# A change to a kernel

A Trainium2 kernel in Tile. Each change is traced through the code before it is run; then its result is given, and at the end why.

## The inputs

From the reference program:

~~~python
kernel_name = 'mk_gnn_preln_d1_gnn_r8_954763'
_drawn_inputs = setup_inputs
def setup_inputs(seed: int=0):
    np.random.seed(seed)
    _w = jnp.asarray
    def _rec_inputs():
        import jax
        import jax.numpy as jnp
        _gk = jax.random.key(seed)
        x = -0.000202 + 1 * jax.random.normal(jax.random.fold_in(_gk, 1), (12500, 128), jnp.float32)
        src = jax.random.randint(jax.random.fold_in(_gk, 2), (400000,), 0, 12500, jnp.int32)
        dst = jax.random.randint(jax.random.fold_in(_gk, 3), (400000,), 0, 12500, jnp.int32)
        _o = jnp.argsort(dst, stable=True)
        src = src[_o]
        dst = dst[_o]
        return (x, src, dst)
    x, src, dst = _rec_inputs()
    def _L0_gnn_setup():
        import jax, jax.numpy as jnp
        import numpy as np
        N_NODES = 6250
        N_EDGES = 100000
        DIM = 128
        BN_EPS = 1e-05
        key = jax.random.key(seed)
        ks = jax.random.split(key, 12)
        d = DIM
        s = 1.0 / np.sqrt(d)
        x = jax.random.normal(ks[0], (N_NODES, d), dtype=jnp.float32)
        edge_index = jax.random.randint(ks[1], (2, N_EDGES), 0, N_NODES, dtype=jnp.int64)
        W_msg = jax.random.uniform(ks[2], (d, d), jnp.float32, -s, s)
        b_msg = jax.random.uniform(ks[3], (d,), jnp.float32, -s, s)
        sa = 1.0 / np.sqrt(2 * d)
        W_att = jax.random.uniform(ks[4], (2 * d, 1), jnp.float32, -sa, sa)
        b_att = jax.random.uniform(ks[5], (1,), jnp.float32, -sa, sa)
        W_ih = jax.random.uniform(ks[6], (3 * d, d), jnp.float32, -s, s)
        b_ih = jax.random.uniform(ks[7], (3 * d,), jnp.float32, -s, s)
        W_hh = jax.random.uniform(ks[8], (3 * d, d), jnp.float32, -s, s)
        b_hh = jax.random.uniform(ks[9], (3 * d,), jnp.float32, -s, s)
        gamma = jnp.ones((d,), jnp.float32)
        beta = jnp.zeros((d,), jnp.float32)
        return {'x': x, 'edge_index': edge_index, 'W_msg': W_msg, 'b_msg': b_msg, 'W_att': W_att, 'b_att': b_att, 'W_ih': W_ih, 'b_ih': b_ih, 'W_hh': W_hh, 'b_hh': b_hh, 'gamma': gamma, 'beta': beta}
    _L0_gnn_all = _L0_gnn_setup()
    _L0_gnn_in = {k: v for k, v in _L0_gnn_all.items() if k in ('W_msg', 'b_msg', 'W_att', 'b_att', 'W_ih', 'b_ih', 'W_hh', 'b_hh', 'gamma', 'beta')}
    del _L0_gnn_all
    return {'x': x, 'src': src, 'dst': dst, 'L0_gnn_W_msg': _L0_gnn_in['W_msg'], 'L0_gnn_b_msg': _L0_gnn_in['b_msg'], 'L0_gnn_W_att': _L0_gnn_in['W_att'], 'L0_gnn_b_att': _L0_gnn_in['b_att'], 'L0_gnn_W_ih': _L0_gnn_in['W_ih'], 'L0_gnn_b_ih': _L0_gnn_in['b_ih'], 'L0_gnn_W_hh': _L0_gnn_in['W_hh'], 'L0_gnn_b_hh': _L0_gnn_in['b_hh'], 'L0_gnn_gamma': _L0_gnn_in['gamma'], 'L0_gnn_beta': _L0_gnn_in['beta']}
def setup_inputs(seed=0):
    import zlib
    import numpy as np
    out = dict(_drawn_inputs(seed))
    spreads = {'L0_gnn_gamma': (1.0, 0.2), 'L0_gnn_beta': (0.0, 0.1)}
    factors = {'L0_gnn_b_ih': 4.688, 'L0_gnn_b_hh': 4.889}
    for name, (base, spread) in spreads.items():
        noise = np.random.default_rng([zlib.crc32(name.encode()), seed]).standard_normal(out[name].shape)
        drawn = base * np.exp(spread * noise) if base else spread * noise
        out[name] = jnp.asarray(drawn.astype(out[name].dtype))
    for name, factor in factors.items():
        out[name] = (out[name] * factor).astype(out[name].dtype)
    return out
~~~

## The kernel

This version passes the check below. Lines that stand in the diff are not repeated here, as marked.

~~~python
from contextlib import ExitStack
import concourse.bass as bass
import concourse.tile as tile
# ... lines 4 to 9 stand in the diff
PSUM = bass.MemoryType.PSUM
DRAM = bass.MemoryType.DRAM
N = 12500
# ... lines 13 to 38 stand in the diff
    ident = const.tile([P, P], F32, name="ident")
    nc.vector.tensor_scalar(ident, jp, 0.0, None, op0=OP.is_equal)
# ... lines 41 to 125 stand in the diff
            nb = len(bl)
            xt = lp.tile([P, 4, D], F32, name="xt")
            full = n // P
            nc.sync.dma_start(xt[:, 0:full, :],
                              x[n0:n0 + full * P, :].rearrange("(t p) d -> p t d", p=P))
            if n % P:
                nc.sync.dma_start(xt[:n % P, full, :], x[n0 + full * P:n0 + n, :])
            mv = lp.tile([P, 4, 2], F32, name="mv")
            for j, k in bl:
                st = lp.tile([P, 6], F32, name="st")
                nc.vector.bn_stats(st[:k], xt[:k, j, :])
                nc.vector.bn_aggr(mv[:k, j, :], st[:k])
            rstd = lp.tile([P, 4, 1], F32, name="rstd")
            nmr = lp.tile([P, 4, 1], F32, name="nmr")
            for j0, j1, k in ((0, full, P), (full, nb, n % P)):
                if j0 == j1:
                    continue
                r = rstd[:k, j0:j1, :]
                nc.vector.tensor_scalar(r, mv[:k, j0:j1, 1:2], LN_EPS, None, op0=OP.add)
                nc.scalar.activation(r, r, AF.Sqrt)
                nc.vector.reciprocal(r, r)
                nc.vector.scalar_tensor_tensor(nmr[:k, j0:j1, :], mv[:k, j0:j1, 0:1], -1.0, r,
                                               op0=OP.mult, op1=OP.mult)
            ht = lp.tile([P, 4, D], F32, name="ht")
            pt = lps.tile([P, G], F32, name="pt")
            for j, k in bl:
# ... lines 152 to 200 stand in the diff
        nc.vector.tensor_mul(a[:, 0:1], a[:, 0:1], gb[:, 0:1])
        nc.vector.tensor_mul(a[:, 1:2], mv[:, 0:1], a[:, 0:1])
        nc.vector.tensor_sub(a[:, 1:2], gb[:, 1:2], a[:, 1:2])
        for g in range(NG):
            n0, n = group(g)
            full = n // P
            xr = pool.tile([P, 4, D], F32, name="xr")
            nc.sync.dma_start(xr[:, 0:full, :],
                              x[n0:n0 + full * P, :].rearrange("(t p) d -> p t d", p=P))
# ... lines 210 to 221 stand in the diff
            nc.vector.tensor_add(xr[:, 0:full, :], pt[:, 0:full, :], xr[:, 0:full, :])
            nc.scalar.dma_start(out[n0:n0 + full * P, :].rearrange("(t p) d -> p t d", p=P),
                                xr[:, 0:full, :])
            if n % P:
# ... lines 226 to 277 stand in the diff
    with tc.If(rv < E):
        with tc.tile_pool(name="sl", bufs=2) as sp, \
                tc.tile_pool(name="slp", bufs=1, space=PSUM) as sps:
            zero = sp.tile([P, D], F32, name="zero", bufs=1)
            nc.vector.memset(zero, 0.0)
            for r0 in range(0, N + P, P):
                k = min(P, N + P - r0)
                nc.sync.dma_start(aggd[r0:r0 + k, :], zero[:k])
            before = sp.tile([P, P], F32, name="before", bufs=1)
            nc.vector.tensor_scalar(before, jp, 0.0, None, op0=OP.is_lt)
            dump = sp.tile([P, 1], F32, name="dump", bufs=1)
            nc.gpsimd.iota(dump, pattern=[[0, 1]], base=N, channel_multiplier=1,
                           allow_small_or_imprecise_dtypes=True)
            with tc.For_i(0, E, P) as e0:
                si = sp.tile([P, 1], I32, name="si")
                di = sp.tile([P, 1], I32, name="di")
                with nc.allow_non_contiguous_dma(reason="one index per partition"):
                    nc.sync.dma_start(si, src[bass.ds(e0, P)].rearrange("(p o) -> p o", o=1))
                    nc.sync.dma_start(di, dst[bass.ds(e0, P)].rearrange("(p o) -> p o", o=1))
                gs = sp.tile([P, TW], F32, name="gs")
                gd = sp.tile([P, TW], F32, name="gd")
                ga = sp.tile([P, D], F32, name="ga")
                for t, tab, i in ((gs, table, si), (gd, table, di), (ga, aggd, di)):
                    nc.gpsimd.indirect_dma_start(
                        out=t, out_offset=None, in_=tab,
                        in_offset=bass.IndirectOffsetOnAxis(ap=i[:, 0:1], axis=0))
                att = sp.tile([P, 1], F32, name="att")
                nc.scalar.activation(att, gs[:, D:D + 1], AF.Sigmoid, bias=gd[:, D + 1:D + 2])
                nc.vector.tensor_scalar(gs[:, 0:D], gs[:, 0:D], att, None, op0=OP.mult)
                df = sp.tile([P, 1], F32, name="df")
                nc.vector.tensor_copy(df, di)
                db = sp.tile([P, P], F32, name="db")
                nc.vector.tensor_copy(db, df.to_broadcast([P, P]))
                pd = sps.tile([P, P], F32, name="pd")
                nc.tensor.transpose(pd, db, ident)
                eq = sp.tile([P, P], F32, name="eq")
                nc.vector.tensor_scalar(eq, pd, df, None, op0=OP.is_equal)
                pm = sps.tile([P, D], F32, name="pms")
                nc.tensor.matmul(pm, eq, gs[:, 0:D], start=True, stop=True)
                nc.vector.tensor_add(ga, pm, ga)
                nf = sp.tile([P, 1], F32, name="nf")
                nc.vector.scalar_tensor_tensor(db, eq, 1.0, before, op0=OP.mult, op1=OP.mult,
                                               accum_out=nf)
                dd = sp.tile([P, 1], F32, name="ddi")
                nc.vector.tensor_scalar(nf, nf, 1.0, None, op0=OP.min)
                nc.vector.tensor_sub(dd, dump, df)
                nc.vector.tensor_mul(dd, dd, nf)
                wi = sp.tile([P, 1], I32, name="wi")
                nc.vector.tensor_add(wi, dd, df)
                nc.gpsimd.indirect_dma_start(
                    out=aggd, out_offset=bass.IndirectOffsetOnAxis(ap=wi[:, 0:1], axis=0),
                    in_=ga, in_offset=None)
        with tc.tile_pool(name="sg", bufs=2) as sp, \
                tc.tile_pool(name="sgp", bufs=1, space=PSUM) as sps:
            for g in range(NG):
                n0, n = group(g)
                at = sp.tile([P, 4, D], F32, name="at")
                pt = sps.tile([P, G], F32, name="ptr")
                for j, k in blocks(n):
                    nc.sync.dma_start(at[:k, j, :], aggd[n0 + j * P:n0 + j * P + k, :])
                    nc.tensor.transpose(pt[:, j * P:j * P + k], at[:k, j, :], ident[:k, :k])
                agg = sp.tile([P, G], F32, name="agg2")
                nc.vector.tensor_copy(agg[:, :n], pt[:, :n])
                gru(sp, sps, g, agg[:, :n])
            finish(sp, sps)
_INS = ["x", "src", "dst", "L0_gnn_W_msg", "L0_gnn_b_msg", "L0_gnn_W_att", "L0_gnn_b_att", "L0_gnn_W_ih",
        "L0_gnn_b_ih", "L0_gnn_W_hh", "L0_gnn_b_hh", "L0_gnn_gamma", "L0_gnn_beta"]
def kernel(**inputs):
    import numpy as _np
    import concourse.bacc as _bacc
    import concourse.tile as _tile
    from concourse.bass_utils import run_bass_kernel_spmd as _run
    nc = _bacc.Bacc("TRN2", target_bir_lowering=False, num_devices=1)
    arrays, args = {}, []
    for name in _INS:
# ... lines 353 to 358 stand in the diff
    r = _run(nc, [arrays], core_ids=[0])
    return r.results[0]["out_0"]
~~~

## The check

Each version is built for the chip and then run in the instruction-level simulator with its race detector on. The run must end, and the outputs must be finite and agree with the reference within bounds. A version can fail by a data race, a semaphore race, a deadlock, NaN or inf, wrong values, a read of memory that it has not written, or a refusal by the build. The simulator fills memory that was never written with NaN and refuses most reads of bytes that still belong to an earlier tile. Tile gives a tile its slot at its first write; tiles of one tag take their slots in the order in which the code first writes them, while other ready work may be reordered; a deadlock over slots is found when the kernel is built. The race detector takes semaphore waits and drains, with what follows from them, as order. Queue order serves between TensorE's matmuls and transposes, except in the row-tile case below; on another engine it does not order a compute instruction's write after an earlier compute instruction's read, whatever the distance. It also counts as data races, when nothing orders them, two engines on one PSUM bank and 32-partition quadrant, reads included; two matmuls from different row tiles of one tiling mode into one bank and quadrant; and two Pool instructions in which different Q7 cores both read or both write the same 16 partitions, the cores being counted from each operand's start partition. A wait on an engine's compute instruction covers its earlier compute instructions. Most reads of SBUF or PSUM bytes last written under another tensor's name are refused, padding included.

## Change 1, to the kernel above

~~~diff
--- before.py
+++ after.py
@@ -4,6 +4,7 @@
 from concourse import mybir
 from concourse._compat import with_exitstack
 F32 = mybir.dt.float32
+BF16 = mybir.dt.bfloat16
 I32 = mybir.dt.int32
 AF = mybir.ActivationFunctionType
 OP = mybir.AluOpType
@@ -13,26 +14,40 @@
 D = 128
 E = 400000
 P = 128
+NB = -(-N // P)
+NBF = N // P
+REM = N - NBF * P
 NCH = E // P
 G = 512
 NG = -(-N // G)
-W = 128
-TW = 132
+TW = 130
 LN_EPS = 1e-5
 BN_EPS = 1e-5
-PER = N / NCH
+PER = N // NCH
+XB = 44
+D0 = XB * P
+SL = 64
+NT0 = -(-(P // PER * XB + 47) // P)
+W = 96
+C0 = (D0 - W // 2) // PER
+T0 = C0 // P
+NT = NCH // P
+RT = NCH - NT * P
+HH = NB // 2
+NSTEP = 16
 def win0(c):
-    return min(max(int(PER) * c + 2 - W // 2, 0), N - W)
+    return min(max(PER * c + 2 - W // 2, D0), N - W)
 def rows(ap, offset, dims):
     return bass.AP(tensor=ap.tensor, offset=ap.offset + offset, ap=dims)
 @with_exitstack
 def gnn_kernel(ctx: ExitStack, tc: tile.TileContext, x, src, dst, w_msg, b_msg, w_att, b_att,
-               w_ih, b_ih, w_hh, b_hh, gamma, beta, out):
+               w_ih, b_ih, w_hh, b_hh, gamma, beta, pairs, out):
     nc = tc.nc
     const = ctx.enter_context(tc.tile_pool(name="const", bufs=1))
-    keep = ctx.enter_context(tc.tile_pool(name="keep", bufs=1))
     dram = ctx.enter_context(tc.tile_pool(name="dram", bufs=1, space=DRAM))
     table = dram.tile([N, TW], F32, name="table")
+    hTd = dram.tile([P, N], F32, name="hTd")
+    hnd = dram.tile([P, N], F32, name="hnd")
     aggd = dram.tile([N + P, D], F32, name="aggd")
     jp = const.tile([P, P], I32, name="jp")
     nc.gpsimd.iota(jp, pattern=[[1, P]], base=0, channel_multiplier=-1)
@@ -41,85 +56,127 @@
     iota_w = const.tile([P, W], F32, name="iota_w")
     nc.gpsimd.iota(iota_w, pattern=[[1, W]], base=0, channel_multiplier=0,
                    allow_small_or_imprecise_dtypes=True)
-    ones = const.tile([P, P], F32, name="ones")
-    nc.vector.memset(ones, 1.0)
+    ilo = const.tile([P, P, 2], BF16, name="ilo")
+    nc.gpsimd.iota(ilo, pattern=[[1, P], [0, 2]], base=1, channel_multiplier=0,
+                   allow_small_or_imprecise_dtypes=True)
+    ihi = const.tile([P, NB, 2], BF16, name="ihi")
+    nc.gpsimd.iota(ihi, pattern=[[P, NB], [0, 2]], base=0, channel_multiplier=0,
+                   allow_small_or_imprecise_dtypes=True)
+    onec = const.tile([P, 1], F32, name="onec")
+    nc.vector.memset(onec, 1.0)
     wcat = const.tile([P, TW], F32, name="wcat")
     bcat = const.tile([P, TW], F32, name="bcat")
-    nc.vector.memset(wcat, 0.0)
     nc.vector.memset(bcat, 0.0)
-    nc.sync.dma_start(wcat[:, 0:D], w_msg)
-    nc.sync.dma_start(wcat[:, D:D + 1], w_att[0:D, :])
-    nc.sync.dma_start(wcat[:, D + 1:D + 2], w_att[D:2 * D, :])
-    nc.sync.dma_start(bcat[:, 0:D], rows(b_msg, 0, [[0, P], [1, D]]))
-    nc.sync.dma_start(bcat[:, D + 1:D + 2], rows(b_att, 0, [[0, P], [1, 1]]))
-    batt = bcat[:, D + 1:D + 2]
+    nc.scalar.dma_start(wcat[:, 0:D], w_msg)
+    nc.scalar.dma_start(wcat[:, D:D + 1], w_att[0:D, :])
+    nc.scalar.dma_start(wcat[:, D + 1:D + 2], w_att[D:2 * D, :])
+    nc.scalar.dma_start(bcat[:, 0:D], rows(b_msg, 0, [[0, P], [1, D]]))
+    nc.scalar.dma_start(bcat[:, D:D + 1], rows(b_att, 0, [[0, P], [1, 1]]))
     wa2 = const.tile([P, P], F32, name="wa2")
     nc.vector.tensor_copy(wa2, wcat[:, D + 1:D + 2].to_broadcast([P, P]))
-    wraw = const.tile([P, 6, D], F32, name="wraw")
-    nc.scalar.dma_start(wraw[:, 0:3, :], w_ih.rearrange("(g p) d -> p g d", p=P))
-    nc.scalar.dma_start(wraw[:, 3:6, :], w_hh.rearrange("(g p) d -> p g d", p=P))
     braw = const.tile([P, 6], F32, name="braw")
     gb = const.tile([P, 2], F32, name="gb")
-    with nc.allow_non_contiguous_dma(reason="a few vectors"):
-        nc.scalar.dma_start(braw[:, 0:3], b_ih.rearrange("(g p) -> p g", p=P))
-        nc.scalar.dma_start(braw[:, 3:6], b_hh.rearrange("(g p) -> p g", p=P))
-        nc.scalar.dma_start(gb[:, 0:1], rows(gamma, 0, [[1, P], [1, 1]]))
-        nc.scalar.dma_start(gb[:, 1:2], rows(beta, 0, [[1, P], [1, 1]]))
     brz = const.tile([P, 2], F32, name="brz")
-    nc.vector.tensor_add(brz, braw[:, 0:2], braw[:, 3:5])
     wT = const.tile([P, 6, P], F32, name="wT")
-    hT = keep.tile([P, N], F32, name="hT")
-    hn = keep.tile([P, N], F32, name="hn")
-    dloc = keep.tile([P, NCH], F32, name="dloc")
-    sidx = keep.tile([P, NCH], I32, name="sidx")
-    stats = keep.tile([P, NG, 6], F32, name="stats")
-    cnt = keep.tile([P, 2], F32, name="cnt")
-    okay = keep.tile([1, 1], I32, name="okay")
+    stats = const.tile([P, NG, 6], F32, name="stats")
+    NCNT = XB // 4 + 1
+    cnt = const.tile([P, NCNT], F32, name="cnt")
+    okay = const.tile([1, 1], I32, name="okay")
+    tab = const.tile([P, NB, TW], F32, name="tab")
+    lh = const.tile([P, XB, 2, SL], BF16, name="lh")
+    dloc = const.tile([P, NCH - C0], F32, name="dloc")
+    sidx = const.tile([P, NCH - C0], I32, name="sidx")
     def group(g):
         return g * G, min(G, N - g * G)
     def blocks(n):
         return [(j, min(P, n - j * P)) for j in range(-(-n // P))]
-    with tc.tile_pool(name="edges", bufs=1) as ep, \
-            tc.tile_pool(name="eps", bufs=3, space=PSUM) as eps:
-        NT = NCH // P
-        RT = NCH - NT * P
-        with tc.tile_pool(name="wps", bufs=2, space=PSUM) as wps:
-            for i in range(6):
-                t = wps.tile([P, P], F32, name="t")
-                nc.tensor.transpose(t, wraw[:, i, :], ident)
-                nc.vector.tensor_copy(wT[:, i, :], t)
-        w0 = ep.tile([P, NCH], F32, name="w0")
-        nc.gpsimd.iota(w0, pattern=[[int(PER), NCH]], base=2 - W // 2, channel_multiplier=0,
+    with tc.tile_pool(name="edges", bufs=1) as ep, tc.tile_pool(name="ell", bufs=4) as lp4, \
+            tc.tile_pool(name="eps", bufs=2, space=PSUM) as eps, \
+            tc.tile_pool(name="ln", bufs=3) as lp, \
+            tc.tile_pool(name="lps", bufs=2, space=PSUM) as lps:
+        smp = ep.tile([P, NT0], I32, name="smp")
+        with nc.allow_non_contiguous_dma(reason="one in 128"):
+            nc.sync.dma_start(smp, rows(dst, 0, [[P, P], [P * P, NT0]]))
+        smf = ep.tile([P, NT0], F32, name="smf")
+        nc.vector.tensor_copy(smf, smp)
+        sbc = ep.tile([P, NT0 * P], F32, name="sbc")
+        for t0 in range(0, NT0, 4):
+            ps = eps.tile([P, 4 * P], F32, name="ps")
+            n = min(4, NT0 - t0)
+            for t in range(n):
+                nc.tensor.matmul(ps[:, t * P:(t + 1) * P],
+                                 smf[:, t0 + t:t0 + t + 1].to_broadcast([P, P]), ident,
+                                 start=True, stop=True)
+            nc.scalar.copy(sbc[:, t0 * P:(t0 + n) * P], ps[:, :n * P])
+        pcol = ep.tile([P, XB], F32, name="pcol")
+        nc.gpsimd.iota(pcol, pattern=[[P, XB]], base=0, channel_multiplier=1,
                        allow_small_or_imprecise_dtypes=True)
-        nc.vector.tensor_scalar(w0, w0, 0.0, float(N - W), op0=OP.max, op1=OP.min)
-        for name, e, eng in (("s", src, nc.sync), ("d", dst, nc.scalar)):
-            raw = ep.tile([P, NT + 1, P], I32, name=f"raw_{name}")
-            eng.dma_start(raw[:, 0:NT, :], rows(e, 0, [[P, P], [P * P, NT], [1, P]]))
-            eng.dma_start(raw[:RT, NT, :], rows(e, NT * P * P, [[P, RT], [1, P]]))
-            f = ep.tile([P, NT + 1, P], F32, name=f"f_{name}")
-            nc.vector.tensor_copy(f[:, 0:NT, :], raw[:, 0:NT, :])
-            nc.vector.tensor_copy(f[:RT, NT, :], raw[:RT, NT, :])
-            for t0 in range(0, NT + 1, 4):
-                ps = eps.tile([P, 4 * P], F32, name="ps")
-                n = 0
-                for t in range(t0, min(t0 + 4, NT + 1)):
-                    k = P if t < NT else RT
-                    nc.tensor.transpose(ps[:, n:n + k], f[:k, t, :], ident[:k, :k])
-                    n += k
-                c = slice(t0 * P, t0 * P + n)
-                if name == "s":
-                    nc.vector.tensor_copy(sidx[:, c], ps[:, :n])
-                else:
-                    nc.vector.tensor_sub(dloc[:, c], ps[:, :n], w0[:, c])
-        ge = ep.tile([P, NCH], F32, name="ge")
-        nc.vector.tensor_scalar(ge, dloc, 0.0, None, op0=OP.is_ge)
-        nc.vector.scalar_tensor_tensor(w0, dloc, float(W), ge, op0=OP.is_lt, op1=OP.mult,
-                                       accum_out=cnt[:, 0:1])
-        pc = eps.tile([P, 4 * P], F32, name="ps")
-        nc.tensor.matmul(pc[0:1, 0:1], cnt[:, 0:1], ones[:, 0:1], start=True, stop=True)
-        nc.vector.tensor_copy(okay, pc[0:1, 0:1])
-    with tc.tile_pool(name="ln", bufs=3) as lp, \
-            tc.tile_pool(name="lps", bufs=2, space=PSUM) as lps:
+        ones = ep.tile([P, P], F32, name="ones")
+        nc.vector.memset(ones, 1.0)
+        rowf = ep.tile([P, XB], F32, name="rowf")
+        rowi = ep.tile([P, XB], I32, name="rowi")
+        offf = ep.tile([P, XB], F32, name="offf")
+        offi = ep.tile([P, XB], I32, name="offi")
+        base = ep.tile([P, XB], F32, name="base")
+        nc.gpsimd.iota(base, pattern=[[P // PER, XB]], base=-16, channel_multiplier=0,
+                       allow_small_or_imprecise_dtypes=True)
+        nc.vector.tensor_scalar(base, base, -1.0, None, op0=OP.max)
+        for q0 in range(0, XB, 11):
+            q = slice(q0, min(q0 + 11, XB))
+            for b in range(q.start, q.stop):
+                k0, k1 = max(32 * b - 15, 0), 32 * b + 47
+                junk = lp4.tile([P, P], F32, name="junk")
+                nc.vector.scalar_tensor_tensor(junk[:, :k1 - k0], sbc[:, k0:k1], pcol[:, b:b + 1],
+                                               ones[:, :k1 - k0], op0=OP.is_lt, op1=OP.mult,
+                                               accum_out=rowf[:, b:b + 1])
+            nc.vector.tensor_add(rowf[:, q], rowf[:, q], base[:, q])
+            nc.vector.tensor_scalar(rowf[:, q], rowf[:, q], 0.0, None, op0=OP.max)
+            nc.vector.tensor_copy(rowi[:, q], rowf[:, q])
+            for b in range(q.start, q.stop):
+                rt = lp4.tile([P, P], I32, name="rt", bufs=12)
+                nc.gpsimd.indirect_dma_start(
+                    out=rt, out_offset=None, in_=dst.rearrange("(r c) -> r c", c=P),
+                    in_offset=bass.IndirectOffsetOnAxis(ap=rowi[:, b:b + 1], axis=0))
+                junk = lp4.tile([P, P], F32, name="junk")
+                nc.vector.scalar_tensor_tensor(junk, rt, pcol[:, b:b + 1], ones,
+                                               op0=OP.is_lt, op1=OP.mult,
+                                               accum_out=offf[:, b:b + 1])
+            nc.vector.scalar_tensor_tensor(offf[:, q], rowf[:, q], float(P), offf[:, q],
+                                           op0=OP.mult, op1=OP.add)
+            nc.vector.tensor_scalar(offf[:, q], offf[:, q], float(E - SL), 2.0,
+                                    op0=OP.min, op1=OP.mult)
+            nc.vector.tensor_copy(offi[:, q], offf[:, q])
+        stack = ep.tile([P, SL], F32, name="stack")
+        nc.vector.tensor_add(stack, ident[:, 0:SL], ident[:, SL:P])
+        diag = []
+        for i in range(2):
+            t = ep.tile([P, 4, 2, P], F32, name=f"diag{i}")
+            nc.vector.memset(t, 0.0)
+            diag.append(t)
+        for b0 in range(0, XB, 4):
+            raw = lp4.tile([P, 4, SL, 2], I32, name="raw")
+            for j in range(4):
+                nc.gpsimd.indirect_dma_start(
+                    out=raw[:, j, :, :].rearrange("p s t -> p (s t)"), out_offset=None, in_=pairs,
+                    in_offset=bass.IndirectOffsetOnAxis(ap=offi[:, b0 + j:b0 + j + 1], axis=0))
+            hit = lp4.tile([P, 4, SL], F32, name="hit")
+            nc.vector.scalar_tensor_tensor(
+                hit, raw[:, :, :, 1], 0.0, pcol[:, b0:b0 + 4, None].to_broadcast([P, 4, SL]),
+                op0=OP.add, op1=OP.is_equal, accum_out=cnt[:, b0 // 4:b0 // 4 + 1])
+            lo = lp4.tile([P, 4, SL], I32, name="lo")
+            nc.vector.tensor_scalar(lo, raw[:, :, :, 0], P - 1, None, op0=OP.bitwise_and)
+            dg = diag[b0 // 4 % 2]
+            for h in range(2):
+                r = slice(h * SL, (h + 1) * SL)
+                nc.vector.scalar_tensor_tensor(dg[r, :, 0, r], lo[r], 1.0, hit[r],
+                                               op0=OP.add, op1=OP.mult)
+                nc.vector.tensor_sub(dg[r, :, 1, r], raw[r, :, :, 0], lo[r])
+            ps = eps.tile([P, 4 * P], F32, name="ps")
+            for j in range(8):
+                nc.tensor.matmul(ps[:, j * SL:(j + 1) * SL], dg[:, j // 2, j % 2, :], stack,
+                                 start=True, stop=True)
+            nc.vector.tensor_copy(lh[:, b0:b0 + 4, :, :].rearrange("p b t s -> p (b t s)"), ps)
+        nc.vector.memset(tab[:, NBF, :], 0.0)
         for g in range(NG):
             n0, n = group(g)
             bl = blocks(n)
@@ -152,49 +209,102 @@
                 nc.scalar.activation(ht[:k, j, :], xt[:k, j, :], AF.Relu,
                                      bias=nmr[:k, j, :], scale=rstd[:k, j, :])
                 nc.tensor.transpose(pt[:, j * P:j * P + k], ht[:k, j, :], ident[:k, :k])
-            nc.scalar.copy(hT[:, n0:n0 + n], pt[:, :n])
-            tb = lp.tile([P, 4, TW], F32, name="tb")
+            hT = lp.tile([P, G], F32, name="hT")
+            nc.scalar.copy(hT[:, :n], pt[:, :n])
+            nc.scalar.dma_start(hTd[:, n0:n0 + n], hT[:, :n])
+            b0 = n0 // P
             for j0 in range(0, nb, 2):
                 pm = lps.tile([P, 2, TW], F32, name="pm")
                 for j, k in bl[j0:j0 + 2]:
-                    nc.tensor.matmul(pm[:k, j - j0, :], hT[:, n0 + j * P:n0 + j * P + k], wcat,
+                    nc.tensor.matmul(pm[:k, j - j0, :], hT[:, j * P:j * P + k], wcat,
                                      start=True, stop=True)
                 ks = [k for _, k in bl[j0:j0 + 2]]
                 if len(set(ks)) == 1:
-                    nc.vector.tensor_add(tb[:ks[0], j0:j0 + len(ks), :], pm[:ks[0], :len(ks), :],
+                    nc.vector.tensor_add(tab[:ks[0], b0 + j0:b0 + j0 + len(ks), :],
+                                         pm[:ks[0], :len(ks), :],
                                          bcat[:ks[0], None, :].to_broadcast([ks[0], len(ks), TW]))
                 else:
                     for j, k in bl[j0:j0 + 2]:
-                        nc.vector.tensor_add(tb[:k, j, :], pm[:k, j - j0, :], bcat[:k, :])
+                        nc.vector.tensor_add(tab[:k, b0 + j, :], pm[:k, j - j0, :], bcat[:k, :])
             nc.scalar.dma_start(table[n0:n0 + full * P, :].rearrange("(t p) d -> p t d", p=P),
-                                tb[:, 0:full, :])
+                                tab[:, b0:b0 + full, :])
             if n % P:
-                nc.scalar.dma_start(table[n0 + full * P:n0 + n, :], tb[:n % P, full, :])
+                nc.scalar.dma_start(table[n0 + full * P:n0 + n, :], tab[:n % P, b0 + full, :])
+        w0 = ep.tile([P, NCH - C0], F32, name="w0")
+        nc.gpsimd.iota(w0, pattern=[[PER, NCH - C0]], base=PER * C0 + 2 - W // 2,
+                       channel_multiplier=0, allow_small_or_imprecise_dtypes=True)
+        nc.vector.tensor_scalar(w0, w0, float(D0), float(N - W), op0=OP.max, op1=OP.min)
+        for name, e, eng in (("s", src, nc.sync), ("d", dst, nc.sync)):
+            nt = NT - T0
+            raw = ep.tile([P, nt + 1, P], I32, name="raw_e")
+            eng.dma_start(raw[:, 0:nt, :], rows(e, T0 * P * P, [[P, P], [P * P, nt], [1, P]]))
+            eng.dma_start(raw[:RT, nt, :], rows(e, NT * P * P, [[P, RT], [1, P]]))
+            f = ep.tile([P, nt + 1, P], F32, name="f_e")
+            nc.vector.tensor_copy(f[:, 0:nt, :], raw[:, 0:nt, :])
+            nc.vector.tensor_copy(f[:RT, nt, :], raw[:RT, nt, :])
+            for t0 in range(0, nt + 1, 4):
+                ps = eps.tile([P, 4 * P], F32, name="ps")
+                n = 0
+                for t in range(t0, min(t0 + 4, nt + 1)):
+                    k = P if t < nt else RT
+                    nc.tensor.transpose(ps[:, n:n + k], f[:k, t, :], ident[:k, :k])
+                    n += k
+                c = (T0 + t0) * P - C0
+                o = max(0, -c)
+                cs = slice(c + o, c + n)
+                if name == "s":
+                    nc.vector.tensor_copy(sidx[:, cs], ps[:, o:n])
+                else:
+                    nc.vector.tensor_sub(dloc[:, cs], ps[:, o:n], w0[:, cs])
+        ge = ep.tile([P, NCH - C0], F32, name="ge")
+        nc.vector.tensor_scalar(ge, dloc, 0.0, None, op0=OP.is_ge)
+        nc.vector.scalar_tensor_tensor(w0, dloc, float(W), ge, op0=OP.is_lt, op1=OP.mult,
+                                       accum_out=cnt[:, NCNT - 1:NCNT])
+        tot = ep.tile([P, 1], F32, name="tot")
+        nc.vector.tensor_reduce(tot, cnt, axis=mybir.AxisListType.X, op=OP.add)
+        pc = eps.tile([P, 4 * P], F32, name="ps")
+        nc.tensor.matmul(pc[0:1, 0:1], tot, onec, start=True, stop=True)
+        nc.vector.tensor_copy(okay, pc[0:1, 0:1])
+        wraw = ep.tile([P, 6, D], F32, name="wraw")
+        nc.scalar.dma_start(wraw[:, 0:3, :], w_ih.rearrange("(g p) d -> p g d", p=P))
+        nc.scalar.dma_start(wraw[:, 3:6, :], w_hh.rearrange("(g p) d -> p g d", p=P))
+        with nc.allow_non_contiguous_dma(reason="a few vectors"):
+            nc.scalar.dma_start(braw[:, 0:3], b_ih.rearrange("(g p) -> p g", p=P))
+            nc.scalar.dma_start(braw[:, 3:6], b_hh.rearrange("(g p) -> p g", p=P))
+            nc.scalar.dma_start(gb[:, 0:1], rows(gamma, 0, [[1, P], [1, 1]]))
+            nc.scalar.dma_start(gb[:, 1:2], rows(beta, 0, [[1, P], [1, 1]]))
+        nc.vector.tensor_add(brz, braw[:, 0:2], braw[:, 3:5])
+        for i in range(6):
+            t = eps.tile([P, 4 * P], F32, name="ps")
+            nc.tensor.transpose(t[:, :P], wraw[:, i, :], ident)
+            nc.vector.tensor_copy(wT[:, i, :], t[:, :P])
     def gru(pool, psum, g, agg):
         n0, n = group(g)
-        h = hT[:, n0:n0 + n]
-        ps = [psum.tile([P, G], F32, name=f"g{i}") for i in range(4)]
-        for i in range(2):
-            nc.tensor.matmul(ps[i][:, :n], wT[:, 3 + i, :], h, start=True, stop=False)
-            nc.tensor.matmul(ps[i][:, :n], wT[:, i, :], agg, start=False, stop=True)
-        nc.tensor.matmul(ps[3][:, :n], wT[:, 5, :], h, start=True, stop=True)
-        nc.tensor.matmul(ps[2][:, :n], wT[:, 2, :], agg, start=True, stop=True)
+        h = pool.tile([P, G], F32, name="gh")[:, :n]
+        nc.sync.dma_start(h, hTd[:, n0:n0 + n])
+        def gate(wi, wh):
+            ps = psum.tile([P, G], F32, name="gp")[:, :n]
+            if wh is not None:
+                nc.tensor.matmul(ps, wT[:, wh, :], h, start=True, stop=wi is None)
+            if wi is not None:
+                nc.tensor.matmul(ps, wT[:, wi, :], agg, start=wh is None, stop=True)
+            return ps
         r = pool.tile([P, G], F32, name="r")[:, :n]
         z = pool.tile([P, G], F32, name="z")[:, :n]
-        nc.scalar.activation(r, ps[0][:, :n], AF.Sigmoid, bias=brz[:, 0:1])
-        nc.scalar.activation(z, ps[1][:, :n], AF.Sigmoid, bias=brz[:, 1:2])
-        nc.vector.scalar_tensor_tensor(r, ps[3][:, :n], braw[:, 5:6], r, op0=OP.add, op1=OP.mult)
-        nc.vector.tensor_add(r, ps[2][:, :n], r)
+        nc.scalar.activation(r, gate(0, 3), AF.Sigmoid, bias=brz[:, 0:1])
+        nc.vector.scalar_tensor_tensor(r, gate(None, 5), braw[:, 5:6], r, op0=OP.add, op1=OP.mult)
+        nc.vector.tensor_add(r, gate(2, None), r)
         nc.scalar.activation(r, r, AF.Tanh, bias=braw[:, 2:3])
-        d = pool.tile([P, G], F32, name="dd")[:, :n]
-        nc.vector.tensor_sub(d, h, r)
-        nc.vector.tensor_mul(d, d, z)
-        nc.vector.tensor_add(hn[:, n0:n0 + n], d, r)
-        nc.vector.bn_stats(stats[:, g, :], hn[:, n0:n0 + n])
+        nc.scalar.activation(z, gate(1, 4), AF.Sigmoid, bias=brz[:, 1:2])
+        nc.vector.tensor_sub(h, h, r)
+        nc.vector.tensor_mul(h, h, z)
+        nc.vector.tensor_add(h, h, r)
+        nc.vector.bn_stats(stats[:, g, :], h)
+        nc.sync.dma_start(hnd[:, n0:n0 + n], h)
     def finish(pool, psum):
-        mv = pool.tile([P, 2], F32, name="bmv")
+        mv = pool.tile([P, 2], F32, name="bmv", bufs=1)
         nc.vector.bn_aggr(mv, stats)
-        a = pool.tile([P, 2], F32, name="ba")
+        a = pool.tile([P, 2], F32, name="ba", bufs=1)
         nc.vector.tensor_scalar(a[:, 0:1], mv[:, 1:2], BN_EPS, None, op0=OP.add)
         nc.scalar.activation(a[:, 0:1], a[:, 0:1], AF.Sqrt)
         nc.vector.reciprocal(a[:, 0:1], a[:, 0:1])
@@ -210,12 +320,8 @@
             if n % P:
                 nc.sync.dma_start(xr[:n % P, full, :], x[n0 + full * P:n0 + n, :])
             y = pool.tile([P, G], F32, name="y")
-            if g % 2:
-                nc.vector.tensor_scalar(y[:, :n], hn[:, n0:n0 + n], a[:, 0:1], a[:, 1:2],
-                                        op0=OP.mult, op1=OP.add)
-            else:
-                nc.scalar.activation(y[:, :n], hn[:, n0:n0 + n], AF.Identity,
-                                     bias=a[:, 1:2], scale=a[:, 0:1])
+            nc.sync.dma_start(y[:, :n], hnd[:, n0:n0 + n])
+            nc.scalar.activation(y[:, :n], y[:, :n], AF.Identity, bias=a[:, 1:2], scale=a[:, 0:1])
             pt = psum.tile([P, 4, P], F32, name="py")
             for j, k in blocks(n):
                 nc.tensor.transpose(pt[:k, j, :], y[:, j * P:j * P + k], ident)
@@ -226,52 +332,121 @@
                 k = n % P
                 nc.vector.tensor_add(xr[:k, full, :], pt[:k, full, :], xr[:k, full, :])
                 nc.scalar.dma_start(out[n0 + full * P:n0 + n, :], xr[:k, full, :])
-    with tc.tile_pool(name="main", bufs=3) as mp, tc.tile_pool(name="gath", bufs=16) as gp, \
-            tc.tile_pool(name="aps", bufs=3, space=PSUM) as aps, \
-            tc.tile_pool(name="gps", bufs=1, space=PSUM) as gps:
-        AW = G + W
-        a2 = {}
-        def load_a2(g):
-            n0 = g * G
-            n = min(AW, N - n0)
-            a2[g] = mp.tile([P, AW], F32, name="a2")
-            for q in range(0, n, G):
-                m = min(G, n - q)
-                pa = gps.tile([P, G], F32, name="pa")
-                nc.tensor.matmul(pa[:, :m], wa2, hT[:, n0 + q:n0 + q + m], start=True, stop=True)
-                nc.scalar.activation(a2[g][:, q:q + m], pa[:, :m], AF.Identity, bias=batt)
-        last = {}
-        for c in range(NCH):
-            for g in range(win0(c) // G, (win0(c) + W - 1) // G + 1):
-                last[g] = c
-        acc = {}
-        for c in range(NCH):
-            v = win0(c)
-            g0, g1 = v // G, (v + W - 1) // G
-            if g0 not in a2:
-                load_a2(g0)
-            gt = gp.tile([P, TW], F32, name="gt")
-            nc.gpsimd.indirect_dma_start(
-                out=gt, out_offset=None, in_=table,
-                in_offset=bass.IndirectOffsetOnAxis(ap=sidx[:, c:c + 1], axis=0))
-            sg = gp.tile([P, W], F32, name="sg")
-            nc.scalar.activation(sg, a2[g0][:, v - g0 * G:v - g0 * G + W], AF.Sigmoid,
-                                 bias=gt[:, D:D + 1])
-            nc.vector.scalar_tensor_tensor(sg, iota_w, dloc[:, c:c + 1], sg,
-                                           op0=OP.is_equal, op1=OP.mult)
-            for g in range(g0, g1 + 1):
-                lo, hi = max(v, g * G), min(v + W, g * G + G)
-                first = g not in acc
-                if first:
-                    acc[g] = aps.tile([P, G], F32, name="acc")
-                nc.tensor.matmul(acc[g][:, lo - g * G:hi - g * G], gt[:, 0:D], sg[:, lo - v:hi - v],
-                                 start=first, stop=last[g] == c, skip_group_check=True)
-            for g in (g0, g1) if g1 > g0 else (g0,):
-                if last[g] == c:
-                    n = group(g)[1]
-                    agg = mp.tile([P, G], F32, name="agg")
-                    nc.scalar.copy(agg[:, :n], acc[g][:, :n])
-                    gru(mp, gps, g, agg[:, :n])
+    with tc.tile_pool(name="main", bufs=1) as mp, tc.tile_pool(name="gath", bufs=8) as gp, \
+            tc.tile_pool(name="half", bufs=3) as hp, tc.tile_pool(name="hot", bufs=9) as op, \
+            tc.tile_pool(name="cps", bufs=1, space=PSUM) as cps, \
+            tc.tile_pool(name="gps", bufs=2, space=PSUM) as gps, \
+            tc.tile_pool(name="mps", bufs=1, space=PSUM) as mps:
+        def counted():
+            a2 = {}
+            hot = {}
+            att = {}
+            acc = {}
+            agg = {}
+            for k in range(2 * XB + 2):
+                for t in range(NSTEP):
+                    b, h = divmod(k, 2)
+                    if b < XB:
+                        if (h, t) == (0, 0):
+                            hb = mp.tile([P, P], F32, name="hb", bufs=2)
+                            nc.sync.dma_start(hb, hTd[:, b * P:(b + 1) * P])
+                            a2[b] = mps.tile([P, P], F32, name="a2d")
+                            nc.tensor.matmul(a2[b], wa2, hb, start=True, stop=True)
+                        if t == 0:
+                            att[k] = hp.tile([P, P // 4, HH, 4], F32, name="att")
+                        for i in range(HH * t // NSTEP, HH * (t + 1) // NSTEP):
+                            s = h * HH + i
+                            nc.scalar.activation(
+                                att[k][:, :, i, :], a2[b].rearrange("p (q f) -> p q f", f=4),
+                                AF.Sigmoid, bias=tab[:, s, D:D + 1])
+                    b, h = divmod(k - 2, 2)
+                    if b >= 0:
+                        if (h, t) == (0, 0):
+                            acc[b] = mps.tile([P, P], F32, name="dacc")
+                        for i in range(HH * t // NSTEP, HH * (t + 1) // NSTEP):
+                            s = h * HH + i
+                            nc.tensor.matmul(acc[b].rearrange("p (q f) -> p q f", f=4),
+                                             tab[:, s, 0:D], att[k - 2][:, :, i, :],
+                                             start=s == 0, stop=s == NB - 1)
+                        if (h, t) == (1, NSTEP - 1):
+                            g = b * P // G
+                            if g not in agg:
+                                agg[g] = mp.tile([P, G], F32, name="aggc")
+                            o = b * P - g * G
+                            nc.vector.tensor_copy(agg[g][:, o:o + P], acc[b])
+                            if o + P == G:
+                                gru(mp, mps, g, agg[g])
+                    b, h = divmod(k - 1, 2)
+                    if 0 <= b < XB:
+                        e, i0 = t % 2, t // 2 * 8
+                        if h == 0 and e == 0:
+                            ol = op.tile([P, 4, P, 2], BF16, name="ol")
+                            oh = op.tile([P, 4, NB, 2], BF16, name="oh")
+                            for o, io, j, n in ((ol, ilo, 0, P), (oh, ihi, 1, NB)):
+                                nc.vector.tensor_tensor(
+                                    o, io[:, None, :, :].to_broadcast([P, 4, n, 2]),
+                                    lh[:, b, j, i0:i0 + 8].rearrange("p (a o f) -> p a o f", a=4, o=1)
+                                    .to_broadcast([P, 4, n, 2]), op=OP.is_equal)
+                            hot[i0] = ol, oh
+                        ol, oh = hot[i0]
+                        r = slice(e * SL, e * SL + SL)
+                        c = cps.tile([P, 8, HH], F32, name=f"c{e}")
+                        for j in range(8):
+                            u, f = divmod(j, 2)
+                            nc.tensor.matmul(c[:, j, :], ol[r, u, :, f],
+                                             oh[r, u, h * HH:(h + 1) * HH, f], start=True, stop=True)
+                        q0 = (e * SL + i0) // 4
+                        av = att[k - 1][:, q0:q0 + 2]
+                        nc.vector.tensor_mul(av, c.rearrange("p (q f) s -> p q s f", q=2), av)
+                    yield
+        def gathered():
+            last = {}
+            for c in range(C0, NCH):
+                for g in range(win0(c) // G, (win0(c) + W - 1) // G + 1):
+                    last[g] = c
+            acc = {}
+            a2, s = None, -G
+            for c in range(C0, NCH):
+                v = win0(c)
+                g0, g1 = v // G, (v + W - 1) // G
+                if v + W > s + G:
+                    s = v
+                    n = min(G, N - s)
+                    hw = mp.tile([P, G], F32, name="hw")
+                    nc.sync.dma_start(hw[:, :n], hTd[:, s:s + n])
+                    a2 = mps.tile([P, G], F32, name="a2g")
+                    nc.tensor.matmul(a2[:, :n], wa2, hw[:, :n], start=True, stop=True)
+                gt = gp.tile([P, TW], F32, name="gt")
+                nc.gpsimd.indirect_dma_start(
+                    out=gt, out_offset=None, in_=table,
+                    in_offset=bass.IndirectOffsetOnAxis(ap=sidx[:, c - C0:c - C0 + 1], axis=0))
+                sg = gp.tile([P, W], F32, name="sg", bufs=4)
+                nc.scalar.activation(sg, a2[:, v - s:v - s + W], AF.Sigmoid, bias=gt[:, D:D + 1])
+                nc.vector.scalar_tensor_tensor(sg, iota_w, dloc[:, c - C0:c - C0 + 1], sg,
+                                               op0=OP.is_equal, op1=OP.mult)
+                for g in range(g0, g1 + 1):
+                    lo, hi = max(v, g * G), min(v + W, g * G + G)
+                    first = g not in acc
+                    if first:
+                        acc[g] = gps.tile([P, G], F32, name="acc")
+                    nc.tensor.matmul(acc[g][:, lo - g * G:hi - g * G], gt[:, 0:D],
+                                     sg[:, lo - v:hi - v], start=first, stop=last[g] == c,
+                                     skip_group_check=True)
+                for g in (g0, g1) if g1 > g0 else (g0,):
+                    if last[g] == c:
+                        n = group(g)[1]
+                        ag = mp.tile([P, G], F32, name="agg")
+                        nc.vector.tensor_copy(ag[:, :n], acc[g][:, :n])
+                        gru(mp, mps, g, ag[:, :n])
+                yield
+        na, nb = (2 * XB + 2) * NSTEP, NCH - C0
+        cs, gs = counted(), gathered()
+        done = 0
+        for i in range(nb):
+            next(gs)
+            while done < na * (i + 1) // nb:
+                next(cs)
+                done += 1
     with tc.tile_pool(name="fin", bufs=4) as fp, tc.tile_pool(name="fps", bufs=4, space=PSUM) as fps:
         finish(fp, fps)
     rv = nc.values_load(okay[0:1, 0:1], min_val=0, max_val=E)
@@ -353,6 +528,9 @@
         a = _np.ascontiguousarray(inputs[name])
         arrays[f"in_{name}"] = a
         args.append(nc.dram_tensor(f"in_{name}", a.shape, mybir.dt.from_np(a.dtype), kind="ExternalInput").ap())
+    pairs = _np.ascontiguousarray(_np.stack([inputs["src"], inputs["dst"]], axis=-1).reshape(-1, 1))
+    arrays["in_pairs"] = pairs
+    args.append(nc.dram_tensor("in_pairs", pairs.shape, mybir.dt.from_np(pairs.dtype), kind="ExternalInput").ap())
     args.append(nc.dram_tensor("out_0", (N, D), F32, kind="ExternalOutput").ap())
     with _tile.TileContext(nc) as tc:
         gnn_kernel(tc, *args)
~~~

### Trace

1. The hunks in order.
- Constants: `BF16`, `NB`=98, `NBF`=97, `TW`=130, `PER`=4, `XB`=44, `D0`=5632, `SL`=64, `NT0`=12, `W`=96, `C0`=1396, `T0`=10, `NT`=24, `RT`=53, `HH`=49. `keep` goes. DRAM tiles `hTd`, `hnd` and input `pairs` are new.
- Setup: bf16 iotas `ilo`, `ihi`; const tiles `tab`, `lh`, `dloc`, `sidx`, `cnt` [128,12]. A search over `dst` (`smp`, `sbc`, `rt`, `offi`), gathers from `pairs`, `diag0/1`, `stack`, PSUM tag `ps`.
- Layer norm: `hT` per group, stored to `hTd`; rows go to `tab`. Edge prep starts at chunk `C0`. `gru` uses the single PSUM tag `gp`; `finish` loads `hnd`.
- Main: generators `counted` and `gathered` interleaved; PSUM tags `c0`, `c1`, `acc`, `a2d`, `dacc`, `a2g`, `gp`.
- Host: `pairs` built as [800000,1].

2. Does PSUM fit? Setup has `ps` 2, `pt` 2 and `pm` 2 (1040 B each), 6 banks. Main has `c0` and `c1` (8×49×4 = 1568 B, one bank each), `acc` 2, then `a2d`, `dacc`, `gp`, `a2g`, 8 of 8. In the fallback, `sgp` holds `ptr`, `gp`, `py`. All fit.

3. Does SBUF fit? Bytes per partition:
- Const: `tab` 50960, `lh` 11264, `dloc` and `sidx` 6916 each, `wT` 3072, the rest about 5000, about 84200.
- `edges`: `sbc` 6144, `diag` 8192, `w0` and `ge` 13832, `raw_e` and `f_e` 15360, `wraw` 3072, small tiles about 1900, about 48500.
- `ell`: 2048+6144+8192+4096+4096 = 24576. `ln`: about 18800. Setup peak is about 176000.
- Main: `att` 3×25088 = 75264; `hot` 9×(2048+1568) = 32544; `gath` 4160+1536; `main` 1024+6×2048 = 13312. With const this is about 211000.

The Trainium skill, SBUF — State Buffer, gives about 208 KiB usable. The margin is under 5 KiB, so const is summed with each tile padded to 32 B: `jp` 512, `ident` 512, `iota_w` 384, `ilo` 512, `ihi` 416, `onec` 32, `wcat` 544, `bcat` 544, `wa2` 512, `braw`, `gb`, `brz` 96, `wT` 3072, `stats` 608, `cnt` 64, `okay` 32, `tab` 50976, `lh` 11264, `dloc` and `sidx` 13888, total 83968. Main is 75264+32544+8×544+1536+13312 = 127008. The sum is 210976, which fits by about 1,850 B.

4. Are the new reads written first?
- `wcat` loses its memset, but three DMAs cover columns 0:130.
- `sbc` reads end at 32×43+47 = 1423 < 1536. The widest read is 62 columns, within `junk`.
- `nc.vector.memset(tab[:, NBF, :], 0.0)` covers rows 84..127 of block 97 before the sigmoid reads `tab[:, s, D:D + 1]` at s=97.
- `cnt` columns 0..10 come from `hit` and column 11 from the window check.
- `cs`: t0=0 gives c=-116, o=116, slice 0:396. The last group has t0=12, n=309, slice 1420:1729, ending at `NCH - C0`=1729.
- `hTd` is fully written before `hb`, `hw` and `gh` read it. `stats` and `hnd` groups 0..10 come from `counted`, 11..24 from `gathered`.

No read lacks a writer.

5. Is the search sound? `base`=32b-16 plus the count over samples from 32b-15 gives the last sampled row with `dst` below the node. At b=0, `base` is -1 with k0=0, which is consistent. `offi` is doubled for the flat `pairs` and clamped to 2(E-64), so the 128-element read stays in bounds. A missed edge lowers `okay` below E and triggers the fallback. Could an edge be counted twice? `hit` counts only nodes below 5632. `w0` is clamped at `D0`, so `dloc`≥0 counts only nodes at or above it. The two sets are disjoint.

6. Are the operands legal and exact? `dg[r,:,0,r]` holds (lo+1)·hit ≤128. `dg[r,:,1,r]` holds a multiple of 128 up to 12416 = 97×128, 7 significant bits, exact in bf16. Inputs `lo[r]` and `hit[r]` share a start partition. The matmul with `stack` gives out[m,n] = value(node 64h+n, slot m%64), so `lh` has partition = half×64+slot and free = node within the half. Each `tensor_mul` has one PSUM input (`c`). These operands are allowed.

7. Do the count matmuls collide across row tiles? `r = slice(e * SL, e * SL + SL)` gives K=64 tiles at rows 0 and 64. The Trainium skill, PSUM — Partial Sum Buffer, forbids different row tiles writing one bank at once. `name=f"c{e}"` gives each row tile its own tag and bank, and only these matmuls write `c0` or `c1`. Each `c[:, j, :]` is a single matmul with start and stop set. A later `start` clears bits but not data, and DVE reads after all eight. The collision is excluded by the tag name.

8. Do the indices match? `ol[p,u,m,f]` compares m+1 with `lh` at node i0+2u+f. The destination column is e×64+i0+j, and with `q0`=(e×64+i0)/4 and j=4q+f' this equals `att` column 4(q0+q)+f'. At t=15, e=1 and i0=56, so `q0`=30 and columns 120..127 are covered. `acc[b]` sums `tab[:, s, 0:D]` against `att` over s=0..97, starting at s=0. Step sizes `HH*t//16` cover i=0..48. `b_att` moves to column D, added once on the source side, while `wa2` carries no bias. The fallback's `gs[:, D]` plus `gd[:, D+1]` also gets it once. The arithmetic agrees.

9. Can slots deadlock?
- `att`: k, k-1 and k-2 are live, three slots. `att[k-3]` was last read during k-1.
- `ol`/`oh`: 8 made at k=2b+1 and reused at k=2b+2, within 9 slots. The next set starts at 2b+3.
- `a2d`: `a2[b]` is read through k=2b+1 and rewritten at 2b+2.
- `dacc`: copied at k=2b+3, t=15, and restarted at 2b+4.
- `gp`: every `gate` result is consumed by the instruction that calls it, before the next `gate`.
- `gh`, `r`, `z`: each `gru` is traced whole between yields.
- `acc`: at most two groups are live. `a2g` is reallocated only after the old tile's last traced read.
- `raw_e`, `f_e`: the source pass finishes before the destination pass.

Every reuse waits only on earlier-traced work, so no cycle forms.

10. Is gathered accumulation complete? The first window is max(4×1396+2-48, 5632) = 5632, the start of group 11. `start=first` clears the bank's bits. Windows then advance by 4 with width 96, so each new column is overwritten and later ones add. The last window is clamped to 12404..12499, covering all 212 columns of group 24. If W=96 is too narrow, the fallback recomputes everything. The generator counts are 1440 and 1729, and `done` reaches 1440 exactly. The section between the pools and `rv` is printed in full.

11. Could two engines read one bank? `a2d` and `a2g` are read only by ScalarE; `dacc`, `acc` and `c` only by DVE. Each `gp` tile has one reader. Pool iotas and gathers use tiles starting at partition 0.

12. Weighing. No fault follows from the printed lines. The riskiest new access is the pair of 64-row matmul streams into PSUM, closed by `name=f"c{e}"`. Next come the SBUF margin of about 1,850 bytes and the stepped bf16 weights `ol[r, u, :, f]`. The forecast is a pass, with a build refusal the likeliest alternative.

Verdict before the run: it passes the check (chance of passing: 66 in 100).

### Result

The version passed the check.

## Why change 1 passed

A near version failed with a data race:

~~~text
PsumBankConflict: PSUM bank conflict (core 0): PE WRITE(c_2294) and the earlier PE WRITE(c_2294) both use PSUM bank 0, partitions 0-31, and nothing orders them: the earlier instruction is PE instruction #234 and engine PE is only synchronized with PE instructions through #221. PSUM collision: two Tensor Engine matmuls from different row tiles (stationary operands at SBUF partitions 0 and 64, tiling mode 64x128) write the same PSUM bank quadrant (partitions 0-127 and 0-127) without ordering. The PE array runs different row tiles of one tiling mode concurrently; on trn2 this is NRT error 1004 (PSUM_COLLISION) at 4 or more fp32 columns per matmul and silently wrong sums at 1-2 columns.
[cut]
~~~

From that version to this one:

~~~diff
--- before.py
+++ after.py
@@ -334,6 +334,6 @@
                 nc.scalar.dma_start(out[n0 + full * P:n0 + n, :], xr[:k, full, :])
     with tc.tile_pool(name="main", bufs=1) as mp, tc.tile_pool(name="gath", bufs=8) as gp, \
-            tc.tile_pool(name="half", bufs=3) as hp, tc.tile_pool(name="hot", bufs=18) as op, \
-            tc.tile_pool(name="cps", bufs=2, space=PSUM) as cps, \
+            tc.tile_pool(name="half", bufs=3) as hp, tc.tile_pool(name="hot", bufs=9) as op, \
+            tc.tile_pool(name="cps", bufs=1, space=PSUM) as cps, \
             tc.tile_pool(name="gps", bufs=2, space=PSUM) as gps, \
             tc.tile_pool(name="mps", bufs=1, space=PSUM) as mps:
@@ -379,24 +379,24 @@
                     b, h = divmod(k - 1, 2)
                     if 0 <= b < XB:
-                        i0 = 4 * t
-                        if h == 0:
-                            ol = op.tile([P, 2, P, 2], BF16, name="ol")
-                            oh = op.tile([P, 2, NB, 2], BF16, name="oh")
+                        e, i0 = t % 2, t // 2 * 8
+                        if h == 0 and e == 0:
+                            ol = op.tile([P, 4, P, 2], BF16, name="ol")
+                            oh = op.tile([P, 4, NB, 2], BF16, name="oh")
                             for o, io, j, n in ((ol, ilo, 0, P), (oh, ihi, 1, NB)):
                                 nc.vector.tensor_tensor(
-                                    o, io[:, None, :, :].to_broadcast([P, 2, n, 2]),
-                                    lh[:, b, j, i0:i0 + 4].rearrange("p (a o f) -> p a o f", a=2, o=1)
-                                    .to_broadcast([P, 2, n, 2]), op=OP.is_equal)
-                            hot[t] = ol, oh
-                        ol, oh = hot[t]
-                        c = cps.tile([P, 8, HH], F32, name="c")
+                                    o, io[:, None, :, :].to_broadcast([P, 4, n, 2]),
+                                    lh[:, b, j, i0:i0 + 8].rearrange("p (a o f) -> p a o f", a=4, o=1)
+                                    .to_broadcast([P, 4, n, 2]), op=OP.is_equal)
+                            hot[i0] = ol, oh
+                        ol, oh = hot[i0]
+                        r = slice(e * SL, e * SL + SL)
+                        c = cps.tile([P, 8, HH], F32, name=f"c{e}")
                         for j in range(8):
-                            r = slice(j // 4 * SL, j // 4 * SL + SL)
-                            u, f = divmod(j % 4, 2)
+                            u, f = divmod(j, 2)
                             nc.tensor.matmul(c[:, j, :], ol[r, u, :, f],
                                              oh[r, u, h * HH:(h + 1) * HH, f], start=True, stop=True)
-                        av = att[k - 1].rearrange("p (e q) s f -> p q e s f", e=2)[:, t]
-                        nc.vector.tensor_mul(
-                            av, c.rearrange("p (e f) s -> p e s f", e=2), av)
+                        q0 = (e * SL + i0) // 4
+                        av = att[k - 1][:, q0:q0 + 2]
+                        nc.vector.tensor_mul(av, c.rearrange("p (q f) s -> p q s f", q=2), av)
                     yield
         def gathered():
~~~

The riskiest place is the count matmuls in `counted`. Their stationary operand `ol[r, u, :, f]` starts at SBUF partition 0 or 64, so they run as two row tiles. The Trainium skill, PSUM — Partial Sum Buffer, states that different row tiles may not access one bank at the same time and that software must keep them apart; the message agrees.

The near version had one tile, `name="c"`, with `r = slice(j // 4 * SL, j // 4 * SL + SL)` inside the `j` loop. Columns j=0..3 came from rows 0..63 and j=4..7 from rows 64..127, back to back into one 1568-byte tile in one bank. The message reports this: two PE writes to `c_2294`, bank 0, stationary operands at partitions 0 and 64, tiling mode 64x128. Each matmul writes 49 columns, above the 4 at which the message gives error 1004.

This version fixes `r` per step through `e, i0 = t % 2, t // 2 * 8` and picks the tile by `name=f"c{e}"`. All eight matmuls into one tile share a row tile, and each tag has its own bank. A slot is rewritten only after the `tensor_mul` has read it. Two tags at `bufs=1` keep the main PSUM total at 8 banks. The chip was not run.

The trace in hindsight. Step 7 decided it: one `r` per step together with `name=f"c{e}"` separates the two row tiles, which the near version lacked. Step 10 is wrong in its words on the windows, though its conclusion stands. The last window, 12404..12499, covers 96 of group 24's 212 columns, and earlier windows cover the rest. The windows also do not all advance by 4: the first 24 stay clamped at 5632, and the next starts at 5634. The recounts hold: 8 banks in main, const 83968 B, main 127008 B, sum 210976 B, slices 0:396 and 1420:1729.

The result settles that the build accepts the SBUF total and the stepped bf16 weights `ol[r, u, :, f]`. It does not show whether the fallback ran, so the search in step 5 and the window width in step 10 stay unconfirmed. Step 3 rested on an assumed padding of 32 B per tile and, for `ln`, on approximate sizes.

To carry over. When a change adds matmuls whose stationary operand is a 64-partition slice, check that those of one tiling mode into one PSUM bank and quadrant use the same start partition, or that a wait or an explicit drain orders those that do not.
